# A change to a kernel

A Trainium2 kernel in raw Bass. Each change is traced through the code before it is run; then its result is given, and at the end why.

## The inputs

From the reference program:

~~~python
kernel_name = 'mk_vit_tower_d1_tok_img768_r4_ff21cc'
~~~

The reference program's inputs, by name, type and shape:

~~~text
x: float32 [32, 3, 96, 96]
L0_tok_ln_weight: float32 [3840]
L0_tok_ln_bias: float32 [3840]
L0_tok_proj_weight: float32 [192, 3840]
L0_tok_proj_bias: float32 [192]
L0_attn_time_decay: float32 [192]
L0_attn_time_first: float32 [192]
L0_attn_mix_k: float32 [192]
L0_attn_mix_v: float32 [192]
L0_attn_mix_r: float32 [192]
L0_attn_Wk: float32 [192, 192]
L0_attn_Wv: float32 [192, 192]
L0_attn_Wr: float32 [192, 192]
L0_attn_Wo: float32 [192, 192]
L0_ffn_gate_weight: float32 [16, 192]
L0_ffn_Wg: float32 [16, 768, 192]
L0_ffn_Wu: float32 [16, 768, 192]
L0_ffn_Wd: float32 [16, 192, 768]
L0_ffn_Ws_g: float32 [384, 192]
L0_ffn_Ws_u: float32 [384, 192]
L0_ffn_Ws_d: float32 [192, 384]
~~~

## The kernel

This version passes the check below. Parts that the changes do not touch are left out, as marked.

~~~python
import concourse.bass as bass
from concourse import mybir
from contextlib import ExitStack
B, CH, HW, PATCH = 32, 3, 96, 16
SEG = (HW // PATCH) ** 2
T = B * SEG
C = 192
CB = C - 128
PD = PATCH * PATCH * 5 * CH
WIN = CH * ((PATCH + 2) ** 2 - 4)
KC = 120
NJ = WIN // KC
NT = T // 128
NS = T // SEG + T // SEG // 2
SA = B
HT = T // 2
E, TOPK = 16, 2
CAP = -(-T // E * TOPK)
HC = CAP // 2
F = 4 * C
# ... lines 21 to 23 left out
XSC = 256.0
WSC = 2048.0
XH = 4 * 128 + 2 * E
FD = FM * C
WE = 2 * F + F + FD
WX = 2 * (2 * F + FD) + 2 * F
RING = 4
ROUNDS = 15
LN_EPS = 1e-5
NEG = -1e38
def vit_tower_kernel(nc, xwin, wshift, kconst, proj_b, chan, wattn, gate_t, wshared, wexp_gu, wexp_d, wexp_last, out):
    fp32 = mybir.dt.float32
    f16 = mybir.dt.float16
# ... lines 37 to 41 left out
    AX = mybir.AxisListType
    ds = bass.ds
    ctx = ExitStack()
    with ctx:
        def sb(name, shape, dt=fp32):
            return ctx.enter_context(nc.sbuf_tensor(name, shape, dt))
        def sem(name):
            return ctx.enter_context(nc.semaphore(name))
# ... lines 50 to 55 left out
        Xq = R2[0:KC, 0:2 * T].rearrange("p (b t) -> p b t", b=2)
        sqs = R2[0:KC, 2 * T:3 * T]
        o_lb = 3 * T
        lbp = R2[0:KC, o_lb:o_lb + 10 * C].rearrange("p (b s c) -> p b s c", b=2, s=5)
        lbs = R2[0:KC, o_lb + 10 * C:o_lb + 15 * C].rearrange("p (s c) -> p s c", s=5)
        KCN = sb("KCN", [KC, NJ, 11])
        ones = sb("ones", [128, 128])
        pbr = sb("pbr", [1, C])
        csum = sb("csum", [128, 2, C])
        st = sb("st", [128, 8, NT])
        nmu, ex2, musq, rstd0, rstd1, rstd2, half = (st[:, k, :] for k in range(7))
        bst = sb("bst", [128, NT, 6])
        bag = sb("bag", [128, NT, 2])
        h = sb("h", [128, NT, C])
        xn = sb("xn", [128, NT, C])
        XW = sb("XW", [128, NT * XH // 2], i32)
        Wc = XW[0:KC, 0:NJ * (C + 1)].bitcast(fp32).rearrange("p (j c) -> p j c", j=NJ)
        xr = XW[:].bitcast(f16).rearrange("p (i c) -> p i c", i=NT)
        ident = sb("ident", [128, 128])
        ident16 = sb("ident16", [128, 128], f16)
# ... lines 76 to 81 stand in the diff
        WGs = sb("WGs", [128, 2, E])
        WGh = sb("WGh", [128, 3, E], f16)
        WS = sb("WS", [128, 2 * (2 * FS + FSM * C) + 2 * FS], f16)
        ring = sb("ring", [128, RING, WX], f16)
        def slot(R, k):
            return R[:, k * SL:(k + 1) * SL].rearrange("p (s t) -> p s t", s=NS)
        def flat(R, k, n=NS * SEG):
            return R[:, k * SL:k * SL + n]
        xt, dx = flat(R2, 0), flat(R2, 1)
        xm = [flat(R2, 2 + m) for m in range(3)]
        kp, mm, cc, aa, bb, vv, bv, er = (slot(R1, k) for k in range(8))
        rf = ring[:].rearrange("p r w -> p (r w)").bitcast(fp32)
        num, den, e1, e2, nn, wp = (slot(rf, k) for k in range(6))
        tt = cc
        yy = flat(R1, 0)
        yA, yB = yy[:, 0:T], yy[:, T:T + HT]
        yv = yy.rearrange("p (s t) -> p s t", s=NS)
        xt2 = R2[:, 0:2 * T].bitcast(f16).rearrange("p (k t) -> p k t", k=4)
        o_fs = 2 * T
# ... lines 101 to 118 left out
        abT = R1[0:HC, o[0]:o[0] + 256].bitcast(f16).rearrange("p (d h q) -> p d h q", d=2, h=2)
# ... lines 120 to 122 left out
        A0 = R1[0:HC, o[0]:o[0] + 1024].bitcast(f16).rearrange("p (g q) -> p g q", g=16)
        o[0] += 1024
        B1 = R1[0:HC, o[0]:o[0] + 2304].bitcast(f16).rearrange("p (g q) -> p g q", g=16)
        o[0] += 2304
        Ld = carve(E * 18)
        L1 = carve(18)
        Lr = carve(HC)
        o_ex = o[0]
        yo = R1[0:HC, o[0]:o[0] + 4 * C].rearrange("p (b h c) -> p b h c", b=2, h=2)
        o[0] += 4 * C
        xg = R1[0:HC, o[0]:o[0] + 4 * XH].bitcast(f16).rearrange("p (b h c) -> p b h c", b=4, h=2)
        o[0] += 4 * XH
        xgi = xg.bitcast(i32)
        xgT = R1[:, o[0]:o[0] + 4 * CAP].bitcast(f16).rearrange("p (b k t) -> p b k t", b=2, k=4)
# ... lines 137 to 139 left out
        assert o[0] <= NJ * T + NJ * 5 * C
        o_hot = 2 * T + 3 * FSM * 384
        sg = R2[:, o_hot:o_hot + FM * CAP].rearrange("p (m t) -> p m t", m=FM)
        hf = R2[:, o_hot + FM * CAP:o_hot + 2 * FM * CAP].rearrange("p (m t) -> p m t", m=FM)
        hT = R2[:, 0:2 * FM * CAP].bitcast(f16).rearrange("p (b x m t) -> p b x m t", b=2, x=2, m=FM)
        assert o_hot + 2 * FM * CAP <= 5 * SL
        small = sb("small", [128, 40])
        cands = sb("cands", [128, 2, 4], i32)
        flip = sb("flip", [128, 1], i32)
        trial = sb("trial", [128, ROUNDS + 1, 4], i32)
        cnt = sb("cnt", [128, 3], bf16)
# ... lines 151 to 158 stand in the diff
        rmask = sb("rmask", [128, E, 2])
        idx = sb("idx", [HC, 2 * E], u32)
        ps = ctx.enter_context(nc.psum_tensor("ps", [128, 8, 512], fp32))
# ... lines 162 to 171 left out
        s_lo = {x: sem(f"s_lo{x}") for x in "GDR"}
        s_shi = sem("s_shi")
        s_slo = sem("s_slo")
        s_xhi = sem("s_xhi")
        s_xlo2 = sem("s_xlo2")
        s_scl = sem("s_scl")
        s_tt = sem("s_tt")
        s_num = sem("s_num")
        s_nn = sem("s_nn")
# ... lines 181 to 187 stand in the diff
        s_xlo = sem("s_xlo")
        s_gwh = sem("s_gwh")
        s_hs = sem("s_hs")
# ... lines 191 to 193 left out
        s_const = sem("s_const")
# ... lines 195 to 204 left out
        s_b = sem("s_b")
        s_var = [sem(f"s_var{k}") for k in range(3)]
        s_rs = [sem(f"s_rs{k}") for k in range(3)]
        s_pl = sem("s_pl")
        s_xn = [sem(f"s_xn{k}") for k in range(2)]
        s_tp = [sem(f"s_tp{k}") for k in range(2)]
        s_xt = [sem(f"s_xt{k}") for k in range(2)]
        s_mix = sem("s_mix")
        s_w = sem("s_w")
        s_pad = sem("s_pad")
        s_proj = sem("s_proj")
        s_ev = sem("s_ev")
# ... lines 217 to 219 left out
        s_y = sem("s_y")
        s_at = sem("s_at")
# ... lines 222 to 251 left out
        def split_hi(a, w, to, f, d, c0=0, c1=None):
            c1 = 2 * f + d if c1 is None else c1
            return a.activation(to[:, c0:c1], w[:, c0:c1], ACT.Copy, scale=WSC)
        def split_hi_last(a, w, to, f, d, u):
            n, p = 2 * f + d, 64 * u
            return a.activation(to[p:p + 64, 2 * n + f * u:2 * n + f * u + f], w[p:p + 64, n:n + f], ACT.Copy, scale=WSC)
        def split_lo(v, w, to, f, d, c0=0, c1=None):
            n = 2 * f + d
            c1 = n if c1 is None else c1
            return v.scalar_tensor_tensor(to[:, n + c0:n + c1], w[:, c0:c1], WSC, to[:, c0:c1], ALU.mult, ALU.subtract)
        def split_lo_last(v, w, to, f, d, u):
            n, p, q = 2 * f + d, 64 * u, 64 - 64 * u
            c = 2 * n + f * u
            return v.scalar_tensor_tensor(to[q:q + 64, c:c + f], w[p:p + 64, n:n + f], WSC, to[p:p + 64, c:c + f],
                                          ALU.mult, ALU.subtract)
        shared_work = [("hidden", c) for c in range(3)]
        for n in range(1, 4):
            shared_work += [("hidden", 3 * n)] * (n < 3) + [("out", 3 * n - 3 + k) for k in range(3)]
            shared_work += [("hidden", 3 * n + k) for k in (1, 2)] * (n < 3)
        parts = {"R": (2 * F + FD, WE), "G": (0, 2 * F), "D": (2 * F, 2 * F + FD)}
# ... lines 272 to 284 stand in the diff
                              ALU.mult).then_inc(s_a1[k], 1)
        @block.sync
        def _(sp):
            sp.dma_start(KCN[:], kconst).then_inc(s_kc, 16)
            sp.dma_start(chn[:], chan).then_inc(s_ch, 16)
# ... lines 290 to 295 left out
            sp.wait_ge(s_y, 3)
# ... lines 297 to 303 left out
            sp.dma_start(xrows.rearrange("(i p) c -> p i c", p=128), XW[:].rearrange("p (i c) -> p i c", i=NT)).then_inc(s_rowd, 16)
# ... lines 305 to 309 left out
            with sp.Fori(1, E // 2) as pair:
                for b in range(2):
                    for x, (c0, c1) in parts.items():
                        sp.wait_ge(s_lo[x], pair * 2 + (b - 1))
                        sp.dma_start(raw[:, b, c0:c1], wpair[x][ds(pair, 1), b].rearrange("a p w -> p (a w)")).then_inc(s_raw[x][b], 16)
        @block.gpsimd
        def _(pool):
            g = nc.gpsimd
            g.memset(half, -0.5)
# ... lines 319 to 362 stand in the diff
            last.then_inc(s_const, 1)
            for j in range(NJ):
                pool.wait_ge(s_lbp, j + 1)
                if j == 0:
                    g.tensor_copy(lbs, lbp[:, 0]).then_inc(s_lb, 1)
                else:
                    pool.wait_ge(s_lb, j)
# ... lines 370 to 379 stand in the diff
                    for w in range(3):
                        for s in range(8):
                            last = g.tensor_copy(GZ[:, w, s, :].rearrange("p (e q) -> p e q", e=E)[:, :, s], WGh[:, w, :])
                    last.then_inc(s_gz, 1)
                    for n, k_ in enumerate(second):
                        q, s0, s1 = groups[k_]
                        fl, cur, prev = views(s0, s1)
                        pool.wait_ge(s_ev, 8 + 2 * k_)
                        pool.wait_ge(s_exp, 4 * n + 4)
# ... lines 389 to 407 stand in the diff
                        g.tensor_tensor(xm[2][:, c0:c1], xm[2][:, c0:c1], xt[:, c0:c1], ALU.add).then_inc(s_mixr, 1)
            for i in range(NT):
                pool.wait_ge(s_xhi, i + 1)
                pool.wait_ge(s_xn[1], i + 1)
                g.tensor_tensor(xr[:, i, 256 + C:512], xn[:, i, 128:C], xr[:, i, C:256], ALU.subtract).then_inc(s_xlo2, 1)
            def first_lo(x):
                pool.wait_ge(s_hi[x], 1)
                w, to, n = raw[:, 0, :], ring[:, 0, :], 2 * F + FD
                if x == "R":
                    for u in range(2):
                        p, q, c = 64 * u, 64 - 64 * u, 2 * n + F * u
                        if u:
                            pool.wait_ge(s_cross, 1)
                        last = g.tensor_tensor(to[q:q + 64, c:c + F], w[p:p + 64, n:n + F], to[p:p + 64, c:c + F],
                                               ALU.subtract)
                        if u == 0:
                            last.then_inc(s_cross, 1)
                else:
                    c0, c1 = parts[x]
                    last = g.tensor_tensor(to[:, n + c0:n + c1], w[:, c0:c1], to[:, c0:c1], ALU.subtract)
# ... lines 428 to 444 stand in the diff
                if e >= 4:
                    pool.wait_ge(s_yo, e - 3)
                for hh in range(2):
                    g.indirect_dma_start(xgi[:, e % 4, hh, :], None, xrows,
                                         bass.IndirectOffsetOnAxis(idx[:, 2 * e + hh:2 * e + hh + 1], 0)).then_inc(s_xg[e % 4], 16)
            def scatter(e):
# ... lines 451 to 454 left out
                for hh in range(2):
                    g.indirect_dma_start(out, bass.IndirectOffsetOnAxis(idx[:, 2 * e + hh:2 * e + hh + 1], 0),
                                         yo[:, e % 2, hh, :], None, compute_op=ALU.add).then_inc(s_add[hh], 16)
# ... lines 458 to 460 left out
            for e in range(E):
                for q in range(2):
                    pool.wait_ge(s_hhi, 2 * e + q + 1)
                    g.tensor_tensor(hT[:, e % 2, 1, 3 * q:3 * q + 3, :], hf[:, 3 * q:3 * q + 3, :],
                                    hT[:, e % 2, 0, 3 * q:3 * q + 3, :], ALU.subtract).then_inc(s_h, 1)
# ... lines 466 to 473 left out
        def _(act):
# ... lines 475 to 489 left out
            a.activation(wdec[:], chn[:, :, 3], ACT.Exp).then_inc(s_w, 1)
            act.wait_ge(s_tp[0], 4)
            a.copy(xt[:, 0:512], ps[:, 0, :])
            a.copy(xt[0:64, T:T + 512], ps[0:64, 3, :])
            act.wait_ge(s_tp[0], 8)
# ... lines 495 to 497 left out
            act.wait_ge(s_tp[0], 9)
            a.copy(xt[:, 1024:T], ps[:, 2, 0:128]).then_inc(s_xt[0], 1)
            a.copy(xt[64:128, T + 448:T + HT], ps[0:64, 5, 0:128]).then_inc(s_xt[0], 1)
            act.wait_ge(s_mix, 5)
            for q, (c0, c1) in enumerate(((0, T), (T, T + HT))):
                a.activation(xm[2][:, c0:c1], dx[:, c0:c1], ACT.Copy, scale=mix1[:, q, 2:3]).then_inc(s_mixp, 1)
            act.wait_ge(s_pad, 4)
            def region(n):
                return ps[:, n % 8, 0:288].rearrange("p (s t) -> p s t", t=SEG)
            def keys_or_values(x, n0):
                for n in range(n0, n0 + 6):
                    q = n % 6
                    act.wait_ge(s_proj, n + 1)
                    a.copy(x[:, 8 * q:8 * q + 8, 1:SEG + 1], region(n)).then_inc(s_ev, 1)
            def exponentials(k_):
                q, s0, s1 = groups[k_]
                for k, x in enumerate((aa, bb, e1, e2)):
                    act.wait_ge(s_arg, 4 * k_ + k + 1)
                    a.activation(x[:, s0:s1, 1:], x[:, s0:s1, 1:], ACT.Exp).then_inc(s_exp, 1)
            keys_or_values(kp, 0)
# ... lines 518 to 539 stand in the diff
                last = split_hi_last(a, raw[:, 1, :], WS, FS, FSM * C, u)
            last.then_inc(s_shi, 1)
            def first_hi(x):
# ... lines 543 to 549 stand in the diff
                        last = a.copy(ring[p:p + 64, 0, 2 * n + F * u:2 * n + F * u + F], raw[p:p + 64, 0, n:n + F])
# ... lines 551 to 557 stand in the diff
            a.activation(scores, ps[:, 7, 0:NT * E].rearrange("p (i e) -> p i e", i=NT), ACT.Exp,
                         scale=-1.0 / (XSC * WSC)).then_inc(s_est, 1)
            for c in range(3 * FSM):
# ... lines 561 to 564 left out
                a.activation(sgs[:, m, :], ps[:, 2 * (c % 2), 0:384], ACT.Silu, scale=1.0 / (XSC * WSC)).then_inc(s_ssg, 1)
                act.wait_ge(s_hs, c + 1)
                if n and m == 0:
                    act.wait_ge(s_dn, 3 * n)
# ... lines 569 to 576 stand in the diff
                split_hi(a, raw[:, 1, :], ring[:, 1, :], F, FD, *parts[x]).then_inc(s_hi[x], 1)
            split_hi_last(a, raw[:, 1, :], ring[:, 1, :], F, FD, 0)
            split_hi_last(a, raw[:, 1, :], ring[:, 1, :], F, FD, 1).then_inc(s_hi["R"], 1)
            act.wait_ge(s_xgt, 1)
            xg_out(0)
            def gates(g4, k):
                e = g4 * 4 + k
                b = k % 2
                static = isinstance(g4, int)
                ahead = not (static and e + 2 >= E)
                landed = 8 * (e - k) + 16 * (k // 2) + 32
                to = ring[:, (k + 2) % RING, :]
                for q in range(2):
                    act.wait_ge(s_eg, 2 * e + q + 1)
                    a.activation(sg[:, 3 * q:3 * q + 3, :], ps[:, q, 0:3 * CAP].rearrange("p (m t) -> p m t", m=3),
                                 ACT.Silu, scale=1.0 / (XSC * WSC)).then_inc(s_sg, 1)
                    if q == 0:
                        if ahead:
                            act.wait_ge(s_raw["R"][b], landed)
                            split_hi_last(a, raw[:, b, :], to, F, FD, 0)
# ... lines 597 to 599 left out
                    a.copy(hT[:, b, 0, 3 * q:3 * q + 3, :], hf[:, 3 * q:3 * q + 3, :]).then_inc(s_hhi, 1)
                    if q == 0 and ahead:
                        split_hi_last(a, raw[:, b, :], to, F, FD, 1).then_inc(s_hi["R"], 1)
# ... lines 603 to 605 left out
                if ahead:
                    for x in "GD":
                        act.wait_ge(s_raw[x][b], landed)
                        split_hi(a, raw[:, b, :], to, F, FD, *parts[x]).then_inc(s_hi[x], 1)
# ... lines 610 to 617 left out
        def _(dve):
# ... lines 619 to 621 left out
            for j in range(NJ):
                dve.wait_ge(s_ws[j], 16)
                v.tensor_scalar(Wc[:, j, 0:C], Ws[:, j, 0, :], KCN[:, j, 0:1], None, ALU.mult).then_inc(s_acc, 1)
                for s in range(1, 5):
                    dve.wait_ge(s_acc, 4 * j + s)
                    v.scalar_tensor_tensor(Wc[:, j, 0:C], Ws[:, j, s, :], KCN[:, j, s:s + 1], Wc[:, j, 0:C],
                                           ALU.mult, ALU.add).then_inc(s_acc if s < 4 else s_wc, 1)
# ... lines 629 to 631 left out
                else:
                    dve.wait_ge(s_sq, j)
                    v.scalar_tensor_tensor(sqs, Xq[:, j % 2, :], KCN[:, j, 10:11], sqs, ALU.mult,
# ... lines 635 to 641 stand in the diff
            v.tensor_scalar(nmu[:, 8:9], ps[:, 4, C:C + 1], -1.0 / PD, None, ALU.mult).then_inc(s_b, 1)
            v.tensor_copy(csum[:, 0, :], ps[:, 5, 0:C]).then_inc(s_b, 1)
            dve.wait_ge(s_b, 2)
            v.tensor_tensor(musq, nmu, nmu, ALU.mult).then_inc(s_b, 1)
            for i in range(NT):
                b, c = tokcol(i)
                if i == 5:
                    dve.wait_ge(s_tok, 2)
                    dve.wait_ge(s_b, 3)
                    v.scalar_tensor_tensor(ex2, ps[:, 6, 0:NT], 1.0 / PD, musq, ALU.mult, ALU.subtract).then_inc(s_var[0], 1)
                v.scalar_tensor_tensor(h[:, i, :], csum[:, 0, :], nmu[:, i:i + 1], ps[:, b, c:c + C],
                                       ALU.mult, ALU.add).then_inc(s_b, 1)
# ... lines 654 to 682 stand in the diff
            v.tensor_copy(WGh[:, 0, :], WGs[:, 0, :])
            v.tensor_copy(WGh[0:64, 2, :], WGs[0:64, 1, :]).then_inc(s_mix, 1)
            dve.wait_ge(s_mix, 1)
# ... lines 686 to 691 stand in the diff
            v.tensor_tensor(dx[:, T + 1:], xt[:, T + 1:], xt[:, T:NS * SEG - 1], ALU.subtract).then_inc(s_mix, 1)
            dve.wait_ge(s_mix, 4)
            v.tensor_copy(dx.rearrange("p (s t) -> p s t", t=SEG)[:, :, 0],
                          xt.rearrange("p (s t) -> p s t", t=SEG)[:, :, 0]).then_inc(s_mix, 1)
            dve.wait_ge(s_mix, 5)
            for m in range(2):
                for q, (c0, c1) in enumerate(((0, T), (T, T + HT))):
                    v.scalar_tensor_tensor(xm[m][:, c0:c1], dx[:, c0:c1], mix1[:, q, m:m + 1], xt[:, c0:c1],
                                           ALU.mult, ALU.add).then_inc(s_mix, 1)
            u = [0]
            def step(ins):
                u[0] += 1
                ins.then_inc(s_v, 1)
                dve.wait_ge(s_v, u[0])
            dve.wait_ge(s_pad, 4)
            for n, (q, s0, s1) in enumerate(groups):
                fl, cur, prev = views(s0, s1)
                dve.wait_ge(s_ev, 2 * n + 2)
                step(v.tensor_tensor_scan(fl(mm), fl(wp), fl(kp), NEG, ALU.add, ALU.max))
                v.scalar_tensor_tensor(cur(cc), prev(mm), wp[:, s0, 1:2], cur(kp), ALU.add, ALU.subtract)
                step(v.scalar_tensor_tensor(cur(nn), cur(kp), chn[:, q, 4:5], prev(mm), ALU.add, ALU.subtract))
                v.tensor_scalar(cur(aa), cur(cc), 0.0, None, ALU.min).then_inc(s_arg, 1)
                v.tensor_scalar(cur(bb), cur(cc), -1.0, 0.0, ALU.mult, ALU.min).then_inc(s_arg, 1)
                v.tensor_scalar(cur(e1), cur(nn), -1.0, 0.0, ALU.mult, ALU.min).then_inc(s_arg, 1)
                v.tensor_scalar(cur(e2), cur(nn), 0.0, None, ALU.min).then_inc(s_arg, 1)
            for n, k_ in enumerate(second):
                q, s0, s1 = groups[k_]
                fl, cur, prev = views(s0, s1)
                dve.wait_ge(s_ev, 8 + 2 * k_)
                dve.wait_ge(s_exp, 4 * n + 2)
                v.tensor_tensor(cur(bv), cur(bb), cur(vv), ALU.mult).then_inc(s_v, 1)
                step(v.tensor_tensor_scan(fl(den), fl(aa), fl(bb), 0.0, ALU.mult, ALU.add))
                u[0] += 1
                dve.wait_ge(s_v, u[0])
                v.tensor_tensor_scan(fl(num), fl(aa), fl(bv), 0.0, ALU.mult, ALU.add).then_inc(s_num, 1)
# ... lines 727 to 754 stand in the diff
                last = split_lo_last(v, raw[:, 1, :], WS, FS, FSM * C, u)
# ... lines 756 to 761 stand in the diff
                else:
                    last = split_lo(v, raw[:, b, :], ring[:, slot_, :], F, FD, *parts[x])
                last.then_inc(s_lo[x], 1)
            r = [0]
            def rs(ins):
                r[0] += 1
                ins.then_inc(s_r, 1)
                dve.wait_ge(s_r, r[0])
# ... lines 770 to 776 stand in the diff
                for c, to in enumerate((scr, gt, eq)):
                    last = v.tensor_scalar(to, sc, cands[:, b % 2, c + 1:c + 2].bitcast(fp32), None, ALU.is_ge, ALU.add,
                                           accum_out=cnt[:, c:c + 1])
                last.then_inc(s_cnt, 1)
            def decide(b):
                dve.wait_ge(s_tot, b + 1)
                rs(v.tensor_scalar(small[:, 4:7], ps[:, 7, 256:259], CAP - 0.5, None, ALU.is_ge, ALU.add,
                                   accum_out=small[:, 7:8]))
                rs(v.tensor_scalar(flip[:], small[:, 7:8], float(1 << (2 * (ROUNDS - 1 - b))), None, ALU.mult))
                rs(v.scalar_tensor_tensor(cands[:, (b + 1) % 2, :], trial[:, b + 1, :], flip[:, 0:1],
                                          cands[:, b % 2, 0:1].to_broadcast([128, 4]), ALU.bitwise_xor, ALU.bitwise_xor))
# ... lines 788 to 794 left out
            def shared_out(i):
                dve.wait_ge(s_dn, i + 1)
                v.scalar_tensor_tensor(h[:, i, :], ps[:, 4 + i % 2, 0:C], 1.0 / (XSC * WSC), h[:, i, :],
                                       ALU.mult, ALU.add).then_inc(s_ysh, 1)
            def rank_above():
                thr = cands[:, ROUNDS % 2, 0:1].bitcast(fp32)
                v.tensor_scalar(gt, sc, thr, None, ALU.is_gt, ALU.add, accum_out=cnt[:, 0:1])
                v.tensor_scalar(eq, sc, thr, None, ALU.is_equal, ALU.add, accum_out=cnt[:, 1:2]).then_inc(s_cnt, 1)
# ... lines 803 to 813 left out
            def place():
# ... lines 815 to 817 left out
                rs(v.tensor_scalar(ai, slt, 1.0 / 18, -9.5 / 18, ALU.mult, ALU.add))
                rs(v.tensor_copy(af, ai))
                v.scalar_tensor_tensor(bf, af, -18.0, slt, ALU.mult, ALU.add).then_inc(s_cnt, 1)
            count(0)
            for b, (kind, i) in enumerate(shared_work):
# ... lines 823 to 834 left out
                    shared_out(i)
                if b == 2:
                    dve.wait_ge(s_est, 1)
# ... lines 838 to 861 stand in the diff
            v.tensor_copy(idx[:], ps[0:HC, 7, 320:320 + 2 * E]).then_inc(s_idx, 1)
            def outputs(g4, k):
                e = g4 * 4 + k
                dve.wait_ge(s_ed, e + 1)
                if not (isinstance(g4, int) and e < 2):
                    dve.wait_ge(s_add[0], (e - 1) * 16)
                    dve.wait_ge(s_add[1], (e - 1) * 16)
                for hh in range(2):
                    last = v.tensor_scalar(yo[:, k % 2, hh, :], ps[0:HC, 5 + k % 2, 256 * hh:256 * hh + C],
                                           xg[:, k, hh, 512:XH].bitcast(fp32)[:, ds(e, 1)], 1.0 / (XSC * WSC),
                                           ALU.mult, ALU.mult)
                last.then_inc(s_yo, 1)
            def hidden(g4, k):
                e = g4 * 4 + k
                ahead = not (isinstance(g4, int) and e + 1 >= E)
                nxt = (e + 1, (k + 1) % RING, (k + 1) % 2)
                if ahead:
                    expert_lo("R", *nxt)
# ... lines 880 to 899 left out
        def _(pe):
# ... lines 901 to 924 left out
            for i in range(NT):
                if i == 0:
                    pe.wait_ge(s_const, 1)
                pe.wait_ge(s_xn[0], i + 1)
                t.transpose(ps[:, i // 4, 128 * (i % 4):128 * (i % 4) + 128], xn[:, i, 0:128], ident[:])
                last = t.transpose(ps[0:64, 3 + i // 4, 128 * (i % 4):128 * (i % 4) + 128], xn[:, i, 128:C], ident[:])
                last.then_inc(s_tp[0], 1)
            pe.wait_ge(s_wa, 16)
            pe.wait_ge(s_xt[0], 2)
            for n in range(18):
                m, q = n // 6, n % 6
                if n >= 8:
                    pe.wait_ge(s_ev, n - 7)
# ... lines 938 to 957 left out
            pe.wait_ge(s_ev, 18)
# ... lines 959 to 963 left out
            pe.wait_ge(s_y, 1)
            for i in range(whole):
                main_channels(i, True)
            pe.wait_ge(s_y, 2)
            for i in range(NT):
# ... lines 969 to 974 left out
                if i < whole:
                    last.then_inc(s_at, 1)
            pe.wait_ge(s_y, 3)
# ... lines 978 to 989 stand in the diff
            pe.wait_ge(s_xt2, 2)
            pe.wait_ge(s_gz, 1)
            terms = ((0, 0), (1, 0), (0, 2), (2, 1), (2, 3))
            for s in range(8):
                for x, (w, k) in enumerate(terms):
                    last = t.matmul(ps[:, 6, 0:CAP], GZ[:, w, s, :], xt2[:, k, CAP * s:CAP * s + CAP],
                                    start=(s == 0 and x == 0), stop=(s == 7 and x == 4))
            last.then_inc(s_sl, 1)
            for i in range(NT):
                for x, (w, k) in enumerate(terms):
                    last = t.matmul(ps[:, 7, E * i:E * i + E], xt2[:, k, 128 * i:128 * i + 128], WGh[:, w, :],
# ... lines 1001 to 1018 left out
            for b, (kind, i) in enumerate(shared_work):
# ... lines 1020 to 1029 left out
                else:
# ... lines 1031 to 1034 left out
                    for m in range(FSM):
                        for y, (x, w) in enumerate(((0, 0), (0, 1), (1, 0))):
# ... lines 1037 to 1045 left out
            pe.wait_ge(s_cnt, ROUNDS + 3)
            for d, x in enumerate((af, bf)):
                for hh in range(2):
# ... lines 1049 to 1062 stand in the diff
                for hh in range(2):
                    for x in range(4):
                        o_ = ps[:, 4, HC * x + HC // 2 * hh:HC * x + HC // 2 * hh + HC // 2]
                        last = t.transpose(o_.bitcast(f16), xg[:, k, hh, 128 * x:128 * x + 128], ident16[0:HC, 0:HC])
                last.then_inc(s_xgt, 1)
            def up(g4, k):
                e = g4 * 4 + k
                b = k % 2
                pe.wait_ge(s_lo["G"], e + 1)
                pe.wait_ge(s_lo["R"], e + 1)
                pe.wait_ge(s_xgs, e + 1)
                for q in range(2):
                    if not (isinstance(g4, int) and e == 0):
# ... lines 1076 to 1084 left out
            def down(g4, k):
                e = g4 * 4 + k
                pe.wait_ge(s_h, 2 * e + 2)
                pe.wait_ge(s_lo["D"], e + 1)
# ... lines 1089 to 1168 left out
~~~

## The check

Each version is built for the chip and then run in the instruction-level simulator with its race detector on. The run must end, and the outputs must be finite and agree with the reference within bounds. A version can fail by a data race, a semaphore race, a deadlock, NaN or inf, wrong values, a read of memory that it has not written, or a refusal by the build. The simulator fills memory that was never written with NaN and refuses most reads of bytes that still belong to an earlier tile.

## Change 1, to the kernel above

~~~diff
--- before.py
+++ after.py
@@ -76,6 +76,7 @@
         chn = sb("chn", [128, 2, 5])
         mix1 = sb("mix1", [128, 2, 3])
         wdec = sb("wdec", [128, 2])
+        early = sb("early", [128, 1])
         WA = sb("WA", [128, 8, C])
         WG = sb("WG", [128, 2, E])
         GZ = sb("GZ", [128, 3, 8, 128], f16)
@@ -151,8 +152,6 @@
         same = sb("same", [128, 128], bf16)
         before = sb("before", [128, 128], bf16)
         samef = sb("samef", [128, 2, 128])
-        iota8 = sb("iota8", [HC, 8], f16)
-        iota18 = sb("iota18", [HC, 18], f16)
         ids = sb("ids", [HC, 16], f16)
         emask = sb("emask", [128, E])
         amask = sb("amask", [128, 4])
@@ -181,7 +180,9 @@
         s_res = sem("s_res")
         s_bn = sem("s_bn")
         s_cross = sem("s_cross")
+        s_mask = sem("s_mask")
         s_ab = sem("s_ab")
+        s_a0 = sem("s_a0")
         s_a1 = [sem(f"s_a1{k}") for k in range(4)]
         s_b1 = sem("s_b1")
         s_xt2 = sem("s_xt2")
@@ -272,13 +273,15 @@
         def tokcol(i):
             return i // 2, 256 * (i % 2)
         wexp = {"G": wexp_gu, "D": wexp_d, "R": wexp_last}
+        ln_parts = ((0, 4), (4, NT))
         groups = ((0, 0, SA // 2), (0, SA // 2, SA), (1, SA, NS))
         second = (0, 2, 1)
+        def transposed_out(copy, j):
+            return copy(xt2[:, 2 * (j % 2):2 * (j % 2) + 2, 512 * (j // 2):512 * (j // 2) + 512],
+                        ps[:, j, :].bitcast(f16).rearrange("p (k t) -> p k t", k=2))
         def views(s0, s1):
             return (lambda x: x[:, s0:s1, :].rearrange("p s t -> p (s t)"), lambda x: x[:, s0:s1, 1:],
                     lambda x: x[:, s0:s1, 0:SEG])
-        def digits(d, k):
-            return abT[:, d, k // 2, :].rearrange("p (e s) -> p s e", e=E)[:, 4 * (k % 2):4 * (k % 2) + 4, :]
         def times_ids(eng, k):
             g4 = slice(4 * k, 4 * k + 4)
             eng.tensor_tensor(A1[:, g4, :], A0[:, g4, :], ids[:, g4].unsqueeze(2).to_broadcast([HC, 4, 128]),
@@ -319,44 +322,28 @@
             g.memset(ones[:], 1.0).then_inc(s_ones, 1)
             g.memset(ident[:], 1.0).then_inc(s_pl, 1)
             g.memset(samef[:], 1.0).then_inc(s_pl, 1)
-            g.memset(emask[:], 1.0).then_inc(s_pl, 1)
-            g.memset(rmask[:], 1.0).then_inc(s_pl, 1)
             g.memset(GZ[:], 0.0).then_inc(s_pl, 1)
-            pool.wait_ge(s_pl, 5)
+            pool.wait_ge(s_pl, 3)
             g.affine_select(out=ident[:], in_=ident[:], compare_op=ALU.is_equal, fill=0.0, base=0,
                             pattern=[[-1, 128]], channel_multiplier=1).then_inc(s_const, 1)
             sv = samef[:, 0, :].rearrange("p (e s) -> p e s", e=E)
             g.affine_select(out=sv, in_=sv, compare_op=ALU.is_ge, fill=0.0, base=0,
                             pattern=[[-8, E], [0, 8]], channel_multiplier=1).then_inc(s_pl, 1)
-            pool.wait_ge(s_pl, 6)
+            pool.wait_ge(s_pl, 4)
             g.affine_select(out=sv, in_=sv, compare_op=ALU.is_ge, fill=0.0, base=7,
                             pattern=[[8, E], [0, 8]], channel_multiplier=-1).then_inc(s_pl, 1)
-            pool.wait_ge(s_pl, 7)
+            pool.wait_ge(s_pl, 5)
             g.affine_select(out=samef[:, 1, :], in_=samef[:, 0, :], compare_op=ALU.is_gt, fill=0.0, base=0,
                             pattern=[[1, 128]], channel_multiplier=-1).then_inc(s_pl, 1)
-            pool.wait_ge(s_pl, 8)
+            pool.wait_ge(s_pl, 6)
             g.tensor_copy(same[:], samef[:, 0, :])
             pool.wait_ge(s_const, 1)
             g.tensor_copy(ident16[:], ident[:])
             g.tensor_copy(before[:], samef[:, 1, :]).then_inc(s_const, 1)
-            g.affine_select(out=emask[:], in_=emask[:], compare_op=ALU.is_ge, fill=0.0, base=0,
-                            pattern=[[-8, E]], channel_multiplier=1).then_inc(s_pl, 1)
-            pool.wait_ge(s_pl, 9)
-            g.affine_select(out=emask[:], in_=emask[:], compare_op=ALU.is_ge, fill=0.0, base=7,
-                            pattern=[[8, E]], channel_multiplier=-1).then_inc(s_const, 1)
-            g.affine_select(out=rmask[:], in_=rmask[:], compare_op=ALU.is_ge, fill=0.0, base=0,
-                            pattern=[[-8, E], [-4, 2]], channel_multiplier=1).then_inc(s_pl, 1)
-            pool.wait_ge(s_pl, 10)
-            g.affine_select(out=rmask[:], in_=rmask[:], compare_op=ALU.is_ge, fill=0.0, base=3,
-                            pattern=[[8, E], [4, 2]], channel_multiplier=-1).then_inc(s_const, 1)
-            g.iota(iota8[:], pattern=[[1, 8]], base=0, channel_multiplier=0,
-                   allow_small_or_imprecise_dtypes=True)
-            g.iota(iota18[:], pattern=[[1, 18]], base=1, channel_multiplier=0,
-                   allow_small_or_imprecise_dtypes=True)
             g.iota(ids[:].rearrange("p (h s) -> p h s", h=2), pattern=[[HC, 2], [CAP, 8]], base=0,
                    channel_multiplier=1, allow_small_or_imprecise_dtypes=True).then_inc(s_const, 1)
             g.memset(trial[:], 0).then_inc(s_const, 1)
-            pool.wait_ge(s_const, 6)
+            pool.wait_ge(s_const, 4)
             for b in range(ROUNDS):
                 for c in range(1, 4):
                     last = g.memset(trial[:, b, c:c + 1], c << (2 * (ROUNDS - 1 - b)))
@@ -370,10 +357,6 @@
                     g.tensor_tensor(lbs, lbs, lbp[:, j % 2], ALU.add).then_inc(s_lb, 1)
             g.memset(wp[:, :, 1:], 0.0)
             g.memset(wp[:, :, 0], NEG).then_inc(s_pad, 1)
-            pool.wait_ge(s_pad, 1)
-            pool.wait_ge(s_w, 1)
-            for q, (s0, s1) in enumerate(((0, SA), (SA, NS))):
-                g.tensor_scalar(wp[:, s0:s1, 1:], wp[:, s0:s1, 1:], wdec[:, q:q + 1], None, ALU.subtract).then_inc(s_pad, 1)
             for k, (v, r) in enumerate(((ex2, rstd0), (bag[:, :, 1], rstd1), (bag[:, :, 1], rstd2))):
                 if k == 2:
                     pool.wait_ge(s_gwh, 2)
@@ -389,19 +372,29 @@
                         g.tensor_tensor(cur(tt), cur(e2), cur(vv), ALU.mult).then_inc(s_tt, 1)
                         pool.wait_ge(s_num, n + 1)
                         g.tensor_tensor(cur(nn), cur(e1), prev(num), ALU.mult).then_inc(s_nn, 1)
-                        pool.wait_ge(s_nn, 2 * n + 1)
+                        pool.wait_ge(s_nn, 3 * n + 1)
                         pool.wait_ge(s_tt, n + 1)
                         g.tensor_tensor(cur(nn), cur(nn), cur(tt), ALU.add).then_inc(s_nn, 1)
-                pool.wait_ge(s_var[k], 1)
-                g.tensor_scalar(r, v, LN_EPS, 1.0 if k < 2 else XSC ** -2, ALU.add, ALU.mult).then_inc(s_pl, 1)
-                pool.wait_ge(s_pl, 11 + k)
-                g.tensor_tensor(r, r, half, ALU.pow).then_inc(s_rs[k], 1)
+                        pool.wait_ge(s_nn, 3 * n + 2)
+                        pool.wait_ge(s_ev, 14 + 2 * k_)
+                        g.tensor_tensor(cur(nn), cur(nn), cur(er), ALU.mult).then_inc(s_nn, 1)
+                for j, (i0, i1) in enumerate(ln_parts):
+                    pool.wait_ge(s_var[k], j + 1 if k else 1)
+                    g.tensor_scalar(r[:, i0:i1], v[:, i0:i1], LN_EPS, 1.0 if k < 2 else XSC ** -2, ALU.add,
+                                    ALU.mult).then_inc(s_pl, 1)
+                    pool.wait_ge(s_pl, 7 + 2 * k + j)
+                    g.tensor_tensor(r[:, i0:i1], r[:, i0:i1], half[:, i0:i1], ALU.pow).then_inc(s_rs[k], 1)
                 if k == 0:
                     g.memset(kp[:, :, 0], NEG)
                     g.memset(mm[:, :, 0], NEG)
                     for x in (vv, aa, bv, bb):
                         last = g.memset(x[:, :, 0], 0.0)
                     last.then_inc(s_pad, 1)
+                    pool.wait_ge(s_pad, 1)
+                    pool.wait_ge(s_w, 1)
+                    for q, (s0, s1) in enumerate(((0, SA), (SA, NS))):
+                        g.tensor_scalar(wp[:, s0:s1, 1:], wp[:, s0:s1, 1:], wdec[:, q:q + 1], None,
+                                        ALU.subtract).then_inc(s_pad, 1)
                 if k == 1:
                     for q, (c0, c1) in enumerate(((0, T), (T, T + HT))):
                         pool.wait_ge(s_mixp, q + 1)
@@ -428,17 +421,17 @@
                 last.then_inc(s_lo[x], 1)
                 if x == "R":
                     pool.wait_ge(s_lo[x], 1)
-            first_lo("G")
             for c in range(3 * FSM):
                 pool.wait_ge(s_hhi_s, c + 1)
                 m = c % FSM
                 g.tensor_tensor(hsT[:, 1, m, :], hsf[:, m, :], hsT[:, 0, m, :], ALU.subtract).then_inc(s_sh, 1)
             pool.wait_ge(s_sh, 3 * FSM)
             first_lo("R")
+            first_lo("G")
+            pool.wait_ge(s_a0, 1)
+            for k in range(1, 4):
+                times_ids(g, k)
             first_lo("D")
-            for k in range(1, 4):
-                pool.wait_ge(s_a1[k], 1)
-                times_ids(g, k)
             pool.wait_ge(s_idx, 1)
             pool.wait_ge(s_rowd, 16)
             def gather(e):
@@ -518,22 +511,21 @@
             exponentials(second[0])
             keys_or_values(vv, 6)
             exponentials(second[1])
+            exponentials(second[2])
             for n in range(12, 18):
                 q = n % 6
                 act.wait_ge(s_proj, n + 1)
-                a.activation(er[:, 8 * q:8 * q + 8, 1:SEG + 1], region(n), ACT.Exp, scale=-1.0).then_inc(s_ev, 1)
-            exponentials(second[2])
+                a.activation(er[:, 8 * q:8 * q + 8, 1:SEG + 1], region(n), ACT.Sigmoid).then_inc(s_ev, 1)
+            a.activation(early[:], chn[:, 0, 3:4], ACT.Exp)
             for i in range(NT):
                 act.wait_ge(s_xn[1], i + 1)
                 a.copy(xr[:, i, 0:C], xn[:, i, :])
                 a.copy(xr[:, i, C:256], xn[:, i, 128:C]).then_inc(s_xhi, 1)
-            for k in range(2):
-                act.wait_ge(s_tp[1], k + 1)
-                last = a.copy(xt2[:, k, 0:1024], ps[:, k, :].bitcast(f16))
-            act.wait_ge(s_tp[1], 4)
-            for k in range(4):
-                last = a.copy(xt2[:, k, 1024:T], ps[:, 4, 64 * k:64 * k + 64].bitcast(f16))
-            last.then_inc(s_xt[1], 1)
+            for j in (0, 2):
+                act.wait_ge(s_tp[1], 4 * (j // 2 + 1))
+                transposed_out(a.copy, j)
+            act.wait_ge(s_tp[1], NT)
+            a.copy(xt2[:, :, 1024:T], ps[:, 4, 0:256].bitcast(f16).rearrange("p (k t) -> p k t", k=4)).then_inc(s_xt[1], 1)
             act.wait_ge(s_rawS, 16)
             split_hi(a, raw[:, 1, :], WS, FS, FSM * C)
             for u in range(2):
@@ -543,7 +535,7 @@
                 c0, c1 = parts[x]
                 act.wait_ge(s_raw[x][0], 16)
                 a.activation(raw[:, 0, c0:c1], raw[:, 0, c0:c1], ACT.Copy, scale=WSC).then_inc(s_scl, 1)
-                act.wait_ge(s_scl, 1 + "GRD".index(x))
+                act.wait_ge(s_scl, 1 + "RGD".index(x))
                 if x == "R":
                     for u in range(2):
                         p, n = 64 * u, 2 * F + FD
@@ -551,7 +543,6 @@
                 else:
                     last = a.copy(ring[:, 0, c0:c1], raw[:, 0, c0:c1])
                 last.then_inc(s_hi[x], 1)
-            first_hi("G")
             act.wait_ge(s_sl, 1)
             a.activation(sc, ps[:, 6, 0:CAP], ACT.Exp, scale=-1.0 / (XSC * WSC)).then_inc(s_es, 1)
             act.wait_ge(s_st, 1)
@@ -569,8 +560,8 @@
                 a.copy(hsT[:, 0, m, :], hsf[:, m, :]).then_inc(s_hhi_s, 1)
             def xg_out(b):
                 a.copy(xgT[:, b, :, :], ps[:, 4, 0:2 * CAP].bitcast(f16).rearrange("p (k t) -> p k t", k=4)).then_inc(s_xgs, 1)
-            first_hi("R")
-            first_hi("D")
+            for x in "RGD":
+                first_hi(x)
             for x in "GDR":
                 act.wait_ge(s_raw[x][1], 16)
             for x in "GD":
@@ -635,7 +626,9 @@
                                            ALU.add).then_inc(s_sq, 1)
             v.memset(small[:], 0.0)
             dve.wait_ge(s_const, 1)
-            v.tensor_reduce(amask[:], ident[:].rearrange("p (q a) -> p a q", a=4), AX.X, ALU.add)
+            v.tensor_reduce(emask[:], ident[:].rearrange("p (a e) -> p e a", e=E), AX.X, ALU.add)
+            v.tensor_reduce(rmask[:], ident[:].rearrange("p (h a e) -> p e h a", h=2, a=4), AX.X, ALU.add)
+            v.tensor_reduce(amask[:], ident[:].rearrange("p (h a e) -> p a h e", h=2, a=4), AX.XY, ALU.add).then_inc(s_mask, 1)
             dve.wait_ge(s_tok, 1)
             v.tensor_scalar(nmu[:, 0:8].rearrange("p (a b) -> p a b", b=2),
                             ps[:, 0:4, :].rearrange("p a (b c) -> p a b c", b=2)[:, :, :, C], -1.0 / PD, None, ALU.mult)
@@ -654,29 +647,28 @@
             dve.wait_ge(s_tok, 3)
             v.tensor_copy(csum[:, 1, :], ps[:, 7, 0:C]).then_inc(s_b, 1)
             dve.wait_ge(s_b, 4 + NT)
-            dve.wait_ge(s_rs[0], 1)
-            for i in range(NT):
-                v.scalar_tensor_tensor(h[:, i, :], h[:, i, :], rstd0[:, i:i + 1], csum[:, 1, :],
-                                       ALU.mult, ALU.add).then_inc(s_b, 1)
             def tile_stats(k, i):
                 v.bn_stats(bst[:, i, :], h[:, i, :]).then_inc(s_bn, 1)
-            def aggregate(k):
-                for i in range(NT):
+            def aggregate(k, i0, i1):
+                for i in range(i0, i1):
                     dve.wait_ge(s_bn, NT * (k - 1) + i + 1)
                     last = v.bn_aggr(bag[:, i, :], bst[:, i, :])
                 last.then_inc(s_var[k], 1)
-            def normalise(k, r):
-                dve.wait_ge(s_rs[k], 1)
-                dve.wait_ge(s_var[k], 1)
-                for i in range(NT):
-                    last = v.tensor_scalar(xn[:, i, 0:C], h[:, i, :], bag[:, i, 0:1], r[:, i:i + 1],
-                                           ALU.subtract, ALU.mult)
-                    last.then_inc(s_xn[k - 1], 1)
-            for i in range(NT):
-                dve.wait_ge(s_b, 5 + NT + i)
-                tile_stats(1, i)
-            aggregate(1)
-            normalise(1, rstd1)
+            def normalise(k, r, j):
+                dve.wait_ge(s_rs[k], j + 1)
+                dve.wait_ge(s_var[k], j + 1)
+                for i in range(*ln_parts[j]):
+                    v.tensor_scalar(xn[:, i, 0:C], h[:, i, :], bag[:, i, 0:1], r[:, i:i + 1],
+                                    ALU.subtract, ALU.mult).then_inc(s_xn[k - 1], 1)
+            for j, (i0, i1) in enumerate(ln_parts):
+                dve.wait_ge(s_rs[0], j + 1)
+                for i in range(i0, i1):
+                    v.scalar_tensor_tensor(h[:, i, :], h[:, i, :], rstd0[:, i:i + 1], csum[:, 1, :],
+                                           ALU.mult, ALU.add).then_inc(s_b, 1)
+                for i in range(i0, i1):
+                    dve.wait_ge(s_b, 5 + NT + i)
+                    tile_stats(1, i)
+                aggregate(1, i0, i1)
             dve.wait_ge(s_wg, 16)
             v.tensor_scalar(WGs[:], WG[:], WSC, None, ALU.mult).then_inc(s_gwh, 1)
             dve.wait_ge(s_gwh, 1)
@@ -686,6 +678,8 @@
             v.tensor_tensor(WGh[:, 1, :], WGs[:, 0, :], WGh[:, 0, :], ALU.subtract)
             v.tensor_tensor(WGh[64:128, 2, :], WGs[0:64, 1, :], WGh[0:64, 2, :], ALU.subtract).then_inc(s_gwh, 1)
             v.tensor_scalar(mix1[:], chn[:, :, 0:3], -1.0, None, ALU.add).then_inc(s_mix, 1)
+            for j in range(2):
+                normalise(1, rstd1, j)
             dve.wait_ge(s_xt[0], 1)
             v.tensor_tensor(dx[:, 1:T], xt[:, 1:T], xt[:, 0:T - 1], ALU.subtract).then_inc(s_mix, 1)
             dve.wait_ge(s_xt[0], 2)
@@ -727,28 +721,33 @@
                 dve.wait_ge(s_exp, 4 * n + 4)
                 step(v.tensor_tensor(cur(bb), cur(e1), prev(den), ALU.mult))
                 step(v.tensor_tensor(cur(bb), cur(bb), cur(e2), ALU.add))
-                dve.wait_ge(s_ev, 14 + 2 * k_)
-                step(v.scalar_tensor_tensor(cur(bb), cur(er), 1.0, cur(bb), ALU.add, ALU.mult))
-                step(v.reciprocal(cur(bb), cur(bb)))
-                dve.wait_ge(s_nn, 2 * n + 2)
-                v.tensor_tensor(yv[:, s0:s1, :], cur(nn), cur(bb), ALU.mult).then_inc(s_y, 1)
-            for i in range(NT):
-                dve.wait_ge(s_at, min(NT, i // 2 * 2 + 2))
-                v.tensor_tensor(h[:, i, :], h[:, i, :], ps[:, i // 2, 256 * (i % 2):256 * (i % 2) + C],
-                                ALU.add).then_inc(s_res, 1)
-                if i:
-                    dve.wait_ge(s_res, i)
-                    tile_stats(2, i - 1)
-            dve.wait_ge(s_res, NT)
-            tile_stats(2, NT - 1)
-            aggregate(2)
-            normalise(2, rstd2)
-            for i in range(NT):
-                dve.wait_ge(s_xhi, i + 1)
-                v.tensor_tensor(xr[:, i, 256:256 + C], xn[:, i, :], xr[:, i, 0:C], ALU.subtract).then_inc(s_xlo, 1)
-            for k in range(2, 4):
-                dve.wait_ge(s_tp[1], k + 1)
-                v.tensor_copy(xt2[:, k, 0:1024], ps[:, k, :].bitcast(f16)).then_inc(s_xt2, 1)
+                sm = (s0 + s1) // 2
+                x, y, xy = bb[:, s0:sm, 1:], bb[:, sm:s1, 1:], mm[:, s0:sm, 1:]
+                step(v.tensor_tensor(xy, x, y, ALU.mult))
+                step(v.reciprocal(xy, xy))
+                v.tensor_tensor(aa[:, s0:sm, 1:], xy, y, ALU.mult)
+                step(v.tensor_tensor(aa[:, sm:s1, 1:], xy, x, ALU.mult))
+                dve.wait_ge(s_nn, 3 * n + 3)
+                v.tensor_tensor(yv[:, s0:s1, :], cur(nn), cur(aa), ALU.mult).then_inc(s_y, 1)
+            for i0, i1 in ln_parts:
+                for i in range(i0, i1):
+                    dve.wait_ge(s_at, min(NT, i // 2 * 2 + 2))
+                    v.tensor_tensor(h[:, i, :], h[:, i, :], ps[:, i // 2, 256 * (i % 2):256 * (i % 2) + C],
+                                    ALU.add).then_inc(s_res, 1)
+                    if i > i0:
+                        dve.wait_ge(s_res, i)
+                        tile_stats(2, i - 1)
+                dve.wait_ge(s_res, i1)
+                tile_stats(2, i1 - 1)
+                aggregate(2, i0, i1)
+            for j, (i0, i1) in enumerate(ln_parts):
+                normalise(2, rstd2, j)
+                for i in range(i0, i1):
+                    dve.wait_ge(s_xhi, i + 1)
+                    v.tensor_tensor(xr[:, i, 256:256 + C], xn[:, i, :], xr[:, i, 0:C], ALU.subtract).then_inc(s_xlo, 1)
+            for j in (1, 3):
+                dve.wait_ge(s_tp[1], 4 * (j // 2 + 1))
+                transposed_out(v.tensor_copy, j).then_inc(s_xt2, 1)
             dve.wait_ge(s_shi, 1)
             split_lo(v, raw[:, 1, :], WS, FS, FSM * C)
             for u in range(2):
@@ -756,6 +755,8 @@
             last.then_inc(s_slo, 1)
             def expert_lo(x, e, slot_, b):
                 dve.wait_ge(s_hi[x], e + 1)
+                if isinstance(e, int) and e == 1:
+                    dve.wait_ge(s_lo[x], 1)
                 if x == "R":
                     split_lo_last(v, raw[:, b, :], ring[:, slot_, :], F, FD, 0)
                     last = split_lo_last(v, raw[:, b, :], ring[:, slot_, :], F, FD, 1)
@@ -770,7 +771,7 @@
             dve.wait_ge(s_es, 1)
             rs(v.tensor_scalar(sc, sc, 1.0, None, ALU.add))
             rs(v.reciprocal(sc, sc))
-            dve.wait_ge(s_const, 7)
+            dve.wait_ge(s_const, 5)
             v.memset(zc, 1.0)
             rs(v.tensor_copy(cands[:, 0, :], trial[:, 0, :]))
             def count(b):
@@ -838,24 +839,25 @@
                     rs(v.tensor_scalar(scores, scores, 1.0, None, ALU.add))
                     v.reciprocal(scores, scores).then_inc(s_row, 1)
             dve.wait_ge(s_rp, 3)
-            v.tensor_copy(abT, ps[0:HC, 6, :].rearrange("p (d h q) -> p d h q", d=2, h=2)).then_inc(s_ab, 1)
+            v.tensor_copy(abT.rearrange("p d h (s e) -> p (d h) s e", s=8),
+                          ps[0:HC, 6, :].rearrange("p (x e s) -> p x s e", x=4, e=E)).then_inc(s_ab, 1)
             dve.wait_ge(s_ab, 1)
-            for k in range(4):
-                v.tensor_tensor(A0[:, 4 * k:4 * k + 4, :].rearrange("p g (e a) -> p g e a", e=E),
-                                digits(0, k).unsqueeze(3).to_broadcast([HC, 4, E, 8]),
-                                iota8[:].unsqueeze(1).unsqueeze(1).to_broadcast([HC, 4, E, 8]),
-                                ALU.is_equal).then_inc(s_a1[k], 1)
-            dve.wait_ge(s_a1[0], 1)
+            digit = abT.rearrange("p d h (s e) -> p d (h s) e", s=8)
+            for a_ in range(8):
+                last = v.tensor_scalar(A0[:, :, E * a_:E * a_ + E], digit[:, 0], float(a_), None, ALU.is_equal)
+            last.then_inc(s_a0, 1)
+            dve.wait_ge(s_a0, 1)
             times_ids(v, 0)
-            for k in range(4):
-                v.tensor_tensor(B1[:, 4 * k:4 * k + 4, :].rearrange("p g (e b) -> p g e b", e=E),
-                                digits(1, k).unsqueeze(3).to_broadcast([HC, 4, E, 18]),
-                                iota18[:].unsqueeze(1).unsqueeze(1).to_broadcast([HC, 4, E, 18]),
-                                ALU.is_equal).then_inc(s_b1, 1)
+            for hh in range(2):
+                for b_ in range(18):
+                    last = v.tensor_scalar(B1[:, 8 * hh:8 * hh + 8, E * b_:E * b_ + E], digit[:, 1, 8 * hh:8 * hh + 8],
+                                           float(b_ + 1), None, ALU.is_equal)
+                last.then_inc(s_b1, 1)
             dve.wait_ge(s_rp, 4)
-            rs(v.tensor_tensor(Ld.rearrange("p (e b) -> p e b", e=E), ps[:, 6, 0:E * 18].rearrange("p (e b) -> p e b", e=E),
-                               emask[:].unsqueeze(2).to_broadcast([128, E, 18]), ALU.mult))
-            rs(v.tensor_reduce(L1, Ld.rearrange("p (e b) -> p b e", e=E), AX.X, ALU.add))
+            dve.wait_ge(s_mask, 1)
+            rs(v.tensor_tensor(Ld.rearrange("p (b e) -> p b e", e=E), ps[:, 6, 0:E * 18].rearrange("p (b e) -> p b e", e=E),
+                               emask[:].unsqueeze(1).to_broadcast([128, 18, E]), ALU.mult))
+            rs(v.tensor_reduce(L1, Ld.rearrange("p (b e) -> p b e", e=E), AX.X, ALU.add))
             v.tensor_tensor(Lr.rearrange("p (a b) -> p a b", a=4), L1.unsqueeze(1).to_broadcast([128, 4, 18]),
                             amask[:].unsqueeze(2).to_broadcast([128, 4, 18]), ALU.mult).then_inc(s_cnt, 1)
             dve.wait_ge(s_rp, 5)
@@ -978,12 +980,13 @@
             for i in range(whole, NT):
                 main_channels(i, False).then_inc(s_at, 1)
             pe.wait_ge(s_const, 2)
-            for k in range(4):
-                for i in range(NT):
-                    pe.wait_ge(s_xhi if k < 2 else s_xlo, i + 1)
-                    if k == 3:
-                        pe.wait_ge(s_xlo2, i + 1)
-                    to = ps[:, k, 64 * i:64 * i + 64] if i < 8 else ps[:, 4, 64 * k:64 * k + 64]
+            for i in range(NT):
+                pe.wait_ge(s_xhi, i + 1)
+                pe.wait_ge(s_xlo, i + 1)
+                pe.wait_ge(s_xlo2, i + 1)
+                for k in range(4):
+                    c = 256 * (k % 2) + 64 * (i % 4)
+                    to = ps[:, 2 * (i // 4) + k // 2, c:c + 64] if i < 8 else ps[:, 4, 64 * k:64 * k + 64]
                     last = t.transpose(to.bitcast(f16), xr[:, i, 128 * k:128 * k + 128], ident16[:])
                 last.then_inc(s_tp[1], 1)
             pe.wait_ge(s_xt[1], 1)
@@ -1049,14 +1052,14 @@
                     last = t.transpose(ps[0:HC, 6, 256 * d + 128 * hh:256 * d + 128 * hh + 128],
                                        x[:, HC * hh:HC * hh + HC], ident[:])
             last.then_inc(s_rp, 1)
-            pe.wait_ge(s_const, 5)
+            pe.wait_ge(s_const, 3)
             for g_ in range(16):
-                pe.wait_ge(s_a1[g_ // 4], 2)
-                pe.wait_ge(s_b1, g_ // 4 + 1)
+                pe.wait_ge(s_a1[g_ // 4], 1)
+                pe.wait_ge(s_b1, g_ // 8 + 1)
                 last = t.matmul(ps[:, 6, 0:E * 18], A1[:, g_, :], B1[:, g_, :], start=(g_ == 0), stop=(g_ == 15))
             last.then_inc(s_rp, 1)
             pe.wait_ge(s_cnt, ROUNDS + 4)
-            pe.wait_ge(s_const, 4)
+            pe.wait_ge(s_mask, 1)
             t.matmul(ps[0:HC, 7, 320:320 + 2 * E], Lr, rmask[:].rearrange("p e h -> p (e h)"), start=True,
                      stop=True).then_inc(s_rp, 1)
             def xg_in(k):
~~~

### Trace

1. Hunks in order.
 - Adds `early`, drops `iota8`/`iota18`, adds `s_mask` and `s_a0`.
 - Adds `ln_parts` and `transposed_out`; drops `digits`.
 - Pool constants: `emask`/`rmask` leave Pool, `s_pl` and `s_const` are renumbered, and the `wp` decay moves after the k=0 norm.
 - Pool k loop: two parts per norm, plus a third `s_nn` step multiplying by `er`.
 - Pool expert 0: order R, G, `times_ids`, D.
 - ACT: Sigmoid gate, `early` Exp, new `xt2` copies, `first_hi` order R, G, D.
 - DVE: masks by reduction, split norms, paired reciprocal, new `abT`/`A0`/`B1` layout, and an extra wait in `expert_lo`.
 - PE: transposes token-tile first; wait values renumbered.

2. `s_pl`. Three memsets (ident, samef, GZ) give 3, matching `wait_ge(s_pl, 3)`. The samef selects give 4, 5, 6, each waited for. In the k loop `7 + 2 * k + j` asks for 7, 8, then 9, 10, then 11, 12; each is reached by the `tensor_scalar` just issued. The numbers agree.

3. `s_const`. Ident gives 1, `before` 2, ids 3, the trial memset 4, and the round loop's last 5. Waits: Pool 1 and 4, DVE 1 and 5, PE 1, 2 (ident16 precedes the `before` copy) and 3 (ids). All are increments of the one Pool queue. DVE's `times_ids(v, 0)` reads ids after its wait for 5.

4. `s_pad` and `wp`. The `wp` memsets give 1, the k=0 memsets 2, and the two decay subtractions 3 and 4. DVE and ACT still wait for 4. Could Pool block on `s_w`? ACT issues `wdec` before its first `s_tp[0]` wait, so it does not depend on this block.

5. Split norms, with T = 1152 and NT = 9. For k=0 `s_var[0]` has one increment, and `j + 1 if k else 1` asks for 1 in both parts. For k=1, DVE issues both `aggregate(1, ...)` calls before `normalise`, so `s_var[1]` reaches 2 and Pool raises `s_rs[1]` twice. `s_b` stands at 4+9=13 before scaling; tile 0 needs 14, tile 4 needs 18, tile 8 needs 22, each after its own `h` write in the same part. Moving `normalise(1)` behind the gate weights adds a wait on `s_wg`, a load; the `s_mix` order (1, mix1 2, dx 3 and 4) is intact.

6. Second norm. At i=4 no earlier tile is pending, because tile 3's stats came after `wait_ge(s_res, 4)`. `s_at` asks 2, 2, 4, 4, 6, ..., 9. `s_bn` runs from 10 to 18. Does Pool read `bag[:, 0:4, 1]` while DVE writes `bag[:, 4:9]`? Yes, but the bytes are disjoint. `normalise(2, rstd2, 0)` raises `s_xn[1]` to 4; ACT's copies give `s_xhi`, and DVE subtracts. ACT needs nothing later from DVE for tiles 0 to 3, so no cycle forms.

7. Pool's `s_nn`. For n=0: product 1, sum 2, gate 3; n=2: 7, 8, 9. DVE waits for `3 * n + 3`. The gate waits `14 + 2 * k_`: k_=0 is regions 12 and 13, k_=2 gives 18. ACT now runs the third `exponentials` before the gate; its arguments need only keys from the first DVE loop, and PE's n=17 needs `s_ev` 10, already given. No stall.

8. Paired reciprocal. Rows are 16 per group, so halves are 8 and 8. `xy` = x·y, then 1/(xy), times y gives 1/x and times x gives 1/y. Could the product be zero or overflow? One of `e1`, `e2` is exp(0)=1 by the min forms. At the first token prev(den)=0 and the huge positive `nn` makes `e2`=1, so the denominator is 1. Later den is at least 1 because one scan factor is 1, and it sums at most 36 bounded terms. `mm` is last read in the first loop; `aa` is last read by the num scan, earlier on DVE. The second `aa` write is a `step`, and the first precedes it on the FIFO queue, so the read is ordered. Sigmoid(r) replaces 1/(1+exp(-r)): the same value.

9. `early` reads `chn`, which `wdec` read before, and nobody reads it. That is legal for ScalarE.

10. PE transposes. Tile i, block k goes to bank `2 * (i // 4) + k // 2`, word `256 * (k % 2) + 64 * (i % 4)`. Tile 0 k=3: bank 1, word 256; tile 5 k=0: bank 2, word 64; tile 8: bank 4, word 64k. `transposed_out` for j=1 writes `xt2[:, 2:4, 0:512]` from bank 1, j=2 writes blocks 0 and 1 of columns 512 to 1023. Readers wait 4, 8 and 9. PE starts bank 2 only while banks 0 and 1 are being read, so banks differ; the Trainium skill's PSUM page makes a same-bank overlap of two engines an error, and none arises. DVE's residual reads of banks 0 to 4 precede `normalise(2)`, hence `s_xhi`. Each 64-word output has even f16 pairs, unit step.

11. Masks. `emask[p, e]` sums ident over `a * 16 + e`, so it is p % 16 == e. `rmask` is that together with p // 64 == h, and `amask` is (p // 16) % 4. The reduction shapes are [128,16], [128,16,2] and [128,4], and ident is ready at `s_const` 1. `s_mask` is waited for by both DVE and PE.

12. Slot tables. `abT` becomes (d h) s e; `digit` has (h s) at stride 16 and extent 16, since 8·16=128. `A0` column is a·16+e, matching p = (a, e). `B1` column is b·16+e with value b+1, as the old iota began at 1. The product row (a, e), column (b, e') is masked to e=e', reduced to 18 values, and lands at (a % 4)·18+b, half a // 4. That is slot 18a+b split at 72. `ids` keeps its (h, s) order. PE's `s_a1` wait is 1 and `s_b1` is `g_ // 8 + 1`: 1 for g 0 to 7, 2 for 8 to 15. Bank 6 is rewritten only after DVE's `abT` copy.

13. Expert 0. ACT scales in order R, G, D, matching `"RGD".index`. Pool R, G need ACT past the shared loop; then `s_a0` needs DVE. Could DVE's new `wait_ge(s_lo[x], 1)` precede `s_a0`? Its `s_hi` wait for 2 already requires ACT past the shared loop, which DVE itself must finish, and the printed span from `place` to `idx` holds no such call. The wait places Pool's increment before DVE's second, closing a semaphore race. Where raw lives is left out.

14. No fault is found on the printed lines. The riskiest new access is DVE's read of `nn` after Pool's extra gate multiply, closed by `dve.wait_ge(s_nn, 3 * n + 3)`. The residual risk lies in unseen aliasing and load waits. The forecast is a pass.

Verdict before the run: it passes the check (chance of passing: 85 in 100).

### Result

The version passed the check.

## Why change 1 passed

A near version failed with a semaphore race:

~~~text
SemaphoreRace: DVE (I-1918) increments semaphore 132:s_loD from 1 to 2 and is not ordered after SP (I-4377)'s wait for it >= 1, which can be met by Pool (I-383) (incremented it to 1) and also by this update: on hardware the wait may pass after either.
~~~

From that version to this one:

~~~diff
--- before.py
+++ after.py
@@ -756,4 +756,6 @@
             def expert_lo(x, e, slot_, b):
                 dve.wait_ge(s_hi[x], e + 1)
+                if isinstance(e, int) and e == 1:
+                    dve.wait_ge(s_lo[x], 1)
                 if x == "R":
                     split_lo_last(v, raw[:, b, :], ring[:, slot_, :], F, FD, 0)
~~~

The easiest place to break is the count on `s_lo["D"]`. Pool's `first_lo("D")` raises it for expert 0 and DVE's `expert_lo` raises it for expert 1. SP's `sp.wait_ge(s_lo[x], pair * 2 + (b - 1))`, at pair 1 and b 0, asks for 1 and then reloads `raw[:, 0]`, which Pool reads.

Change 1 moves `first_lo("D")` behind `times_ids`. Before, it came ahead on Pool's queue, so `s_a1`, PE's matmuls and DVE's `dve.wait_ge(s_rp, 4)` also covered it, provided the expert 1 call for D (left out; only the one for R is printed, in `hidden`) follows; that it does is likely. Now that chain covers R and G only. DVE's own wait, `dve.wait_ge(s_hi[x], e + 1)`, concerns ACT and says nothing of Pool.

The near version lacked the two added lines. Its message names `s_loD`: DVE I-1918 raises it from 1 to 2, and SP's I-4377 wait for 1 can be met by Pool's I-383 or by that update. The deciding rule, from the message and the repair, is that an increment able to meet a wait meant for another increment must be ordered after that wait or, as the repair does, after that other increment. `dve.wait_ge(s_lo[x], 1)` at expert 1 puts DVE's increment after Pool's, so SP's wait can only mean Pool's work. What a chip does with the near version was not run.

The trace in hindsight. The forecast was right. Step 13 decided it: it found that the new wait "places Pool's increment before DVE's second, closing a semaphore race". Step 14 ranked the `nn` read as riskiest instead. One statement is false: step 10's "PE starts bank 2 only while banks 0 and 1 are being read"; bank 2 waits only on tile 4's `s_xhi`, `s_xlo` and `s_xlo2`, never on those reads. The banks differ, so its close stands. Step 13's deadlock check rested on left-out lines holding the `expert_lo` calls; the run settles that no deadlock arises, and the open doubts over aliasing and load waits in the simulator.

To carry over. When work that raises a shared counter is moved later on its queue, check whether the next engine's increment of that counter was ordered only through the old position. Each increment that can meet an earlier wait needs its own ordering.
